# A change to a kernel

A Trainium2 kernel in raw Bass. Each change is traced through the code before it is run; then its result is given, and at the end why.

## The inputs

From the reference program:

~~~python
kernel_name = 'mk_conv_preact_d2_conv_nchw512_r4_bf2af3'
~~~

The reference program's inputs, by name, type and shape:

~~~text
x: float32 [8, 128, 16, 16]
L0_conv_sin: float32 [256, 16]
L0_conv_cos: float32 [256, 16]
L0_conv_w_qkvo: float32 [512, 128]
L0_conv_b_qkvo: float32 [512]
L0_conv_w_lepe: float32 [128, 1, 5, 5]
L0_conv_b_lepe: float32 [128]
L0_conv_w_proj: float32 [128, 128]
L0_conv_b_proj: float32 [128]
L1_conv_norm_w: float32 [128]
L1_conv_norm_b: float32 [128]
L1_conv_W_in: float32 [128, 32]
L1_conv_conv_w: float32 [64, 1, 4]
L1_conv_conv_b: float32 [64]
L1_conv_W_x: float32 [34, 64]
L1_conv_W_dt: float32 [64, 2]
L1_conv_b_dt: float32 [64]
L1_conv_A_log: float32 [64, 16]
L1_conv_D: float32 [64]
L1_conv_W_out: float32 [32, 64]
L1_conv_proj_w: float32 [128, 128]
L1_conv_proj_b: float32 [128]
L1_conv_skip_scale: float32 [1]
~~~

## The kernel

This version passes the check below. Parts that the changes do not touch are left out, as marked.

~~~python
from contextlib import ExitStack
import concourse.bass as bass
from concourse import mybir
F32 = mybir.dt.float32
BF16 = mybir.dt.bfloat16
ALU = mybir.AluOpType
ACT = mybir.ActivationFunctionType
AX_X = mybir.AxisListType.X
P = 128
B, C, H, W = 8, 128, 16, 16
T = H * W
HEADS, HD = 8, 16
Q, CM = 4, 32
DI, DS, DCONV, DTR = 64, 16, 4, 2
GROUPS, DD = 8, 8
KS, PAD = 5, 2
WP = W + 2 * PAD
ROUNDS = 9
SHIFTS = (0, 1, WP, WP + 1)
GN_EPS = LN_EPS = 1e-5
NPARTS = 3
def columns(widths):
    at, out = 0, {}
    for name, width in widths:
        out[name] = (at, width)
        at += width
    return out, at
W0, W0_COLS = columns([("wqkvo", 4 * C), ("bqkvo", 4), ("wlepe", Q * ROUNDS), ("blepe", 1), ("wproj", C),
                       ("bproj", 1), ("cos", T), ("sin", T)])
# ... lines 30 to 38 stand in the diff
            return ctx.enter_context(nc.sbuf_tensor(name, shape, dt))
        sems = {}
        def S(name):
            if name not in sems:
                sems[name] = ctx.enter_context(nc.semaphore(name))
            return sems[name]
# ... lines 45 to 52 stand in the diff
        negA0, negA = sb("negA0", [P, GROUPS]), sb("negA", [P, GROUPS])
        bout = sb("bout", [P, 1])
        pick = sb("pick", [P, 4, P], BF16)
        xg0, e_qk, r_qk = sb("xg0", [P, T]), sb("e_qk", [P, 2, T]), sb("r_qk", [P, 2, T])
        QK, kraw = sb("QK", [P, 2, T]), sb("kraw", [P, T])
        qsum, Mq, nmx, Ex, sumE, rE, ksum, Mk = (sb(n, [P, w]) for n, w in (
            ("qsum", 1), ("Mq", P), ("nmx", 1), ("Ex", T), ("sumE", 1), ("rE", 1), ("ksum", 1), ("Mk", P)))
        vS, oS = sb("vS", [P, T]), [sb(f"oS_{j}", [P, T]) for j in range(2)]
        vpad = sb("vpad", [P, WP * WP + SHIFTS[-1]])
        V4 = sb("V4", [P, Q, WP * WP])
        t1, t2 = sb("t1", [P, 2, T]), sb("t2", [P, 2, T])
        QKR = [sb(f"QKR_{j}", [P, 2, T]) for j in range(2)]
# ... lines 65 to 72 stand in the diff
        xk = [sb(f"xk_{j}", [P, T]) for j in range(2)]
        xs = [sb(f"xs_{j}", [P, 2, T]) for j in range(2)]
        zs = [sb(f"zs_{j}", [P, 2, T]) for j in range(2)]
        ab, rl, em, lnu, um1, cor, dl1 = (sb(n, [P, 2 * T]) for n in ("ab", "rl", "em", "lnu", "um1", "cor", "dl1"))
        Z = sb("Z", [P, 2, 2 * T])
        parts = [sb(f"part{i}", [P, 2, 2 * T], BF16) for i in range(NPARTS)]
# ... lines 79 to 87 left out
        F0, F1, F2, F3, Y, D = (ctx.enter_context(nc.psum_tensor(n, [P, 512], F32))
                                for n in ("F0", "F1", "F2", "F3", "Y", "D"))
# ... lines 90 to 92 left out
        def wt(name, i=0, n=None, rows=P):
            for tile, table in ((W0s, W0), (W1s, W1), (CCs, CC)):
                if name in table:
                    a, w = table[name]
                    n = w if n is None else n
                    return tile[0:rows, a + i:a + i + n]
        def wait(eng, name, count):
            if not isinstance(count, int) or count > 0:
                eng.wait_ge(S(name), count)
# ... lines 102 to 108 left out
        def periods(eng, chains, start, unit, finish):
            weights, front, mid, tail, back = chains
# ... lines 111 to 113 left out
            def period(b, j, ahead=3, behind=True):
# ... lines 115 to 123 left out
                for g in range(GROUPS):
                    seg = iter(range(SIDES * g, SIDES * (g + 1)))
                    unit(b, j, g, lambda: segment(works, next(seg)), ahead > 0)
            f, m, t, w = PROLOGUE
            run([begin(tail, 0, 0, t[0]), begin(mid, 0, 0, m[0]), begin(mid, 1, 1, m[1]), begin(front, 0, 0, f[0]),
                 begin(front, 1, 1, f[1]), begin(front, 2, 0, f[2]), begin(weights, 0, 0, w[0])], 5 * SEGMENTS)
            start()
            period(0, 0, behind=False)
            with eng.Fori(0, (B - 4) // 2) as pair:
                period(2 * pair + 1, 1)
                period(2 * pair + 2, 0)
            for left in (2, 1, 0):
                period(B - 1 - left, (B - 1 - left) % 2, ahead=left)
            finish()
            run([begin(back, B - 1, 1)], SEGMENTS)
# ... lines 139 to 145 stand in the diff
        xn_dram = nc.dram_tensor("xn_scratch", [P, DCONV - 1 + T], F32).ap()
        bc_dram = nc.dram_tensor("bc_scratch", [2, DS, 2 * 2 * T], F32).ap()
        x_dram = x.rearrange("b c h w -> c b (h w)")
        out_dram = out.rearrange("b c h w -> c b (h w)")
# ... lines 150 to 189 stand in the diff
                            p0 = 64 * half + 32 * kg
# ... lines 191 to 197 stand in the diff
                for _ in range(SIDES):
                    side()
            def weights(b, j):
                yield from ()
            periods(sp, (weights, front, mid, tail, back), lambda: None, unit, lambda: None)
            sp.wait_ge(S("stored"), 16 * B)
        @block.tensor
        def _(pe):
# ... lines 206 to 246 stand in the diff
                    nc.tensor.transpose(F0[:, P * blk:P * blk + P], QKR[j][:, 1, P * blk:P * blk + P], wt("ident"))
# ... lines 248 to 262 stand in the diff
                        wait(pe, "xl_ready", b)
                    at = 2 * (n // 3) * WP + 2 * (n % 3)
                    for q in range(Q):
                        img = V4[:, q, :].rearrange("p (h w) -> p h w", h=WP)
                        last = mm(F1[CM * q:CM * q + CM, 0:T], wpatch[:, ROUNDS * q + n, :],
# ... lines 268 to 293 stand in the diff
                    last = mm(F2[DI * half:DI * half + DI, :], wtap[:], quarters(half), start=True, stop=True)
                last.then_inc(S("xp_done"), 1)
                yield 6
                pe.wait_ge(S("xs_ready"), b + 1)
# ... lines 298 to 324 stand in the diff
                wait(pe, "decay_ready", 2 * u + half)
                mm(D[:], pick[0:NPARTS * 32, g % 4, :], R[j][:, g // 4, 0, half, :],
                   start=True, stop=True).then_inc(S("delta_bc"), 1)
            def broadcast_du(u, j, g):
                wait(pe, "b_ready", u)
                for half in range(2):
                    last = mm(DU[:, half, :], pick[0:NPARTS * 32, g % 4, :], R[j][:, g // 4, 1, half, :],
                              start=True, stop=True)
                last.then_inc(S("du_bc"), 1)
            def collect(b, g):
                pe.wait_ge(S("hc_ready"), GROUPS * b + g + 1)
                if g == 0:
                    wait(pe, "y1_ready", b)
                for half in range(2):
                    last = mm(Y[64 * half:64 * half + 64, :], wt("place", DI * g, DI),
                              hst[g % 4][:, 512 * half:512 * half + 512], start=(g == 0), stop=(g == GROUPS - 1))
                last.then_inc(S("y_summed"), 1)
# ... lines 342 to 350 stand in the diff
                ahead = g + LEAD < GROUPS or more
                side()
                if ahead:
                    if g + LEAD == GROUPS:
                        pe.wait_ge(S("regrouped"), 16 * 4 * NPARTS * (b + 2))
                    broadcast_delta(u, j2, g2, 0)
# ... lines 357 to 362 left out
                elif not isinstance(b, int) or b > 0:
                    collect(b - 1, GROUPS + g - LAG)
                side()
                if ahead:
                    broadcast_delta(u, j2, g2, 1)
            def finish():
                for g in range(GROUPS - LAG, GROUPS):
                    collect(B - 1, g)
            setup()
            periods(pe, (weights, front, mid, tail, back), start, unit, finish)
# ... lines 373 to 436 stand in the diff
                wait(act, "y1_ready", b - 1)
                af(flat(xs[j][:]), F2[:], ACT.Silu, bias=wt("convb")).then_inc(S("xs_ready"), 1)
                act.wait_ge(S("z_done"), b + 1)
# ... lines 440 to 455 stand in the diff
                nc.scalar.copy(bc[:], F2[0:2 * 2 * DS, :]).then_inc(S("bc_ready"), 1)
                yield 12
# ... lines 458 to 476 stand in the diff
                if half == 0:
                    wait(act, "h_ready", u - 3)
                act.wait_ge(S("delta_bc"), 2 * u + half + 1)
                af(dec[g % 4][:, 2 * half:2 * half + 2, 1:T], D[:].rearrange("p (q t) -> p q t", q=2)[:, :, 1:T],
                   ACT.Exp, scale=negA[:, g:g + 1]).then_inc(S("decay_ready"), 1)
            def start():
                act.wait_ge(S("negA_ready"), 1)
                for g in range(LEAD):
                    for half in range(2):
                        decay(g, g, half)
            def unit(b, j, g, side, more):
                u, g2 = GROUPS * b + g + LEAD, (g + LEAD) % GROUPS
                for half in range(2):
                    side()
                    side()
                    if g + LEAD < GROUPS or more:
# ... lines 493 to 499 stand in the diff
        @block.gpsimd
        def _(pool):
            tt = nc.gpsimd.tensor_tensor
            nc.gpsimd.memset(vpad[:], 0.0).then_inc(S("vpad_zero"), 1)
            for j in range(2):
                nc.gpsimd.memset(XN[j][:, 0:DCONV - 1], 0.0).then_inc(S("borders_zero"), 1)
            for tile in dec:
# ... lines 507 to 532 stand in the diff
                side()
                side()
                u = GROUPS * b + g
                pool.wait_ge(S("h_ready"), u + 1)
                if g == 0:
                    pool.wait_ge(S("bc_copied"), 16 * 2 * (b + 1))
                tt(hst[g % 4][:], hst[g % 4][:], flat(Cs[j][:]), ALU.mult).then_inc(S("hc_ready"), 1)
                side()
                side()
            def weights(b, j):
                yield from ()
            periods(pool, (weights, front, mid, tail, back), lambda: None, unit, lambda: None)
        @block.vector
# ... lines 546 to 691 stand in the diff
                                       op0=ALU.add, op1=ALU.add).then_inc(S("f3_read"), 1)
            def times_b(b, u, j, g):
                dve.wait_ge(S("du_bc"), u + 1)
                if g == 0:
                    dve.wait_ge(S("bc_copied"), 16 * 2 * (b + 1))
                wait(dve, "h_ready", u - 1)
                v.tensor_tensor(bin_[g % 2][:], flat(DU[:]), flat(Bs[j][:]), ALU.mult).then_inc(S("b_ready"), 1)
            def unit(b, j, g, side, more):
                u = GROUPS * b + g
                if g + 1 < GROUPS:
# ... lines 702 to 708 left out
                wait(dve, "y_summed", u - 3)
                v.tensor_tensor_scan(hst[g % 4][:], flat(dec[g % 4][:]), bin_[g % 2][:], 0.0,
                                     ALU.mult, ALU.add).then_inc(S("h_ready"), 1)
# ... lines 712 to 714 left out
            periods(dve, (weights, front, mid, tail, back), lambda: times_b(0, 0, 0, 0), unit, lambda: None)
def kernel(**inputs):
# ... lines 717 to 729 left out
    wlepe = np.zeros((2, 2, CM, Q, 3, 3), f)
    w5 = np.zeros((C, 6, 6), f)
    w5[:, :KS, :KS] = a["L0_conv_w_lepe"][:, 0]
    wlepe[:] = w5.reshape(Q, CM, 3, 2, 3, 2).transpose(3, 5, 1, 0, 2, 4)
    wlepe = wlepe.reshape(P, Q * ROUNDS)
    w0 = pack(W0, W0_COLS, {
        "wqkvo": a["L0_conv_w_qkvo"].T, "bqkvo": a["L0_conv_b_qkvo"].reshape(4, C).T,
        "wlepe": wlepe, "blepe": col(a["L0_conv_b_lepe"]),
# ... lines 738 to 741 left out
    wz = np.zeros((DCONV, CM, DI), f)
    wz[DCONV - 1] = W_in[DI:].T
    for qq in range(2):
        for half in range(2):
            c, m = slice(CM * (2 * qq + half), CM * (2 * qq + half) + CM), slice(DI * half, DI * half + DI)
            wout[m, qq, c] = W_out.T
    wbc = np.zeros((2, DI, 2, 2 * DS), f)
    for half in range(2):
        wbc[half, :, half] = W_x[DTR:].T
    wbc = wbc.reshape(P, 2 * 2 * DS)
    both = lambda v: np.concatenate([v, v], 0)
    w1 = pack(W1, W1_COLS, {
        "lnw": col(a["L1_conv_norm_w"]), "lnb": col(a["L1_conv_norm_b"]), "wxp": np.tile(W_in[:DI].T, (DCONV, 1)), "wz": wz.reshape(P, DI),
        "convw": np.repeat(a["L1_conv_conv_w"][:, 0, :].T, CM, 0),
# ... lines 756 to 758 left out
        "alog": a["L1_conv_A_log"].reshape(GROUPS, DD * DS).T, "D": col(both(a["L1_conv_D"])), "wout": wout,
# ... lines 760 to 762 left out
    ident = np.eye(P, dtype=f)
    head = (c[:, None] // HD == c[None] // HD).astype(f)
    rot = np.zeros((P, P), f)
    rot[c[1::2], c[0::2]] = -1
    rot[c[0::2], c[1::2]] = 1
    pick = np.zeros((NPARTS, 32, 4, P), f)
    place = np.zeros((P, GROUPS, DI), f)
    for g in range(GROUPS):
        place[c, g, DD * g + c // DS] = 1
    for s in range(4):
        pick[:, DD * s + c // DS, s, c] = 1
    cc = pack(CC, CC_COLS, {
        "ident": ident, "head": head, "headq": head * f(HD ** -0.5 / T), "rot": rot,
        "group": (c[:, None] // 4 == c[None] // 4).astype(f) / 4,
        "groupsum": (c[:, None] // 4 == c[None] // 4).astype(f) / (4 * T), "center": ident - f(1 / C),
        "mean": np.full((P, P), 1 / C, f), "zeps": np.full((P, 1), 1e-6, f),
        "half": (c[:, None] // DI == c[None] // DI).astype(f), "eps": np.full((P, 1), LN_EPS, f),
        "ident32": ident[:, :CM] + ident[:, CM:2 * CM] + ident[:, 2 * CM:3 * CM] + ident[:, 3 * CM:],
        "pick": pick.reshape(NPARTS * 32, 4 * P), "place": place})
    nc = bacc.Bacc("TRN2", target_bir_lowering=False, num_devices=1)
    arrays, args = {}, []
    for name, v in (("x", a["x"]), ("w0", w0), ("w1", w1), ("cc", cc)):
        arrays[name] = np.ascontiguousarray(v)
        args.append(nc.dram_tensor(name, v.shape, mybir.dt.from_np(v.dtype), kind="ExternalInput").ap())
    out = nc.dram_tensor("out", (B, C, H, W), F32, kind="ExternalOutput").ap()
# ... lines 788 to 790 left out
~~~

## The check

Each version is built for the chip and then run in the instruction-level simulator with its race detector on. The run must end, and the outputs must be finite and agree with the reference within bounds. A version can fail by a data race, a semaphore race, a deadlock, NaN or inf, wrong values, a read of memory that it has not written, or a refusal by the build. The simulator fills memory that was never written with NaN and refuses most reads of bytes that still belong to an earlier tile. The race detector takes semaphore waits and drains, with what follows from them, as order. Queue order serves between TensorE's matmuls and transposes, except in the row-tile case below; on another engine it does not order a compute instruction's write after an earlier compute instruction's read, whatever the distance. It also counts as data races, when nothing orders them, two engines on one PSUM bank and 32-partition quadrant, reads included; two matmuls from different row tiles of one tiling mode into one bank and quadrant; and two Pool instructions in which different Q7 cores both read or both write the same 16 partitions, the cores being counted from each operand's start partition. A wait on an engine's compute instruction covers its earlier compute instructions. Most reads of SBUF or PSUM bytes last written under another tensor's name are refused, padding included.

## Change 1, to the kernel above

~~~diff
--- before.py
+++ after.py
@@ -30,9 +30,9 @@
 W1, W1_COLS = columns([("lnw", 1), ("lnb", 1), ("wxp", DI), ("wz", DI), ("convw", DI), ("convb", 1),
                        ("wBC", 2 * 2 * DS), ("wdt_in", P), ("wdt_out", P), ("bdt", 1), ("alog", GROUPS), ("D", 1),
                        ("wout", 2 * P), ("pw", C), ("pb", 1), ("skip", 1)])
-CC, CC_COLS = columns([("group", P), ("ident", P), ("head", P), ("headq", P), ("rot", P), ("groupsum", P),
-                       ("center", P), ("mean", P), ("half", P), ("eps", 1), ("zeps", 1),
-                       ("pick", 4 * P), ("place", GROUPS * DI), ("ident32", CM)])
+CC, CC_COLS = columns([("group", P), ("ident", P), ("head", P), ("headq", P), ("rot", P), ("groupsum", P), ("center", P),
+                       ("mean", P), ("half", P), ("eps", 1), ("zeps", 1), ("pick", 4 * P), ("place", GROUPS * DI),
+                       ("ident32", CM)])
 def block_kernel(nc, x, w0, w1, cc, out):
     with ExitStack() as ctx:
         def sb(name, shape, dt=F32):
@@ -45,8 +45,8 @@
         X = sb("X", [P, B, T])
         W0s, W1s, CCs = sb("W0s", [P, W0_COLS]), sb("W1s", [P, W1_COLS]), sb("CCs", [P, CC_COLS])
         gst, gmv, gin = sb("gst", [P, B, 6]), sb("gmv", [P, B, 2]), sb("gin", [P, B, 2])
-        gavg, gnv, gln, grs, gnm = (sb(n, [P, B, w]) for n, w in
-                                    (("gavg", 2), ("gnv", 1), ("gln", 1), ("grs", 1), ("gnm", 1)))
+        gavg, gnv, gln, grs, gsq = (sb(n, [P, B, w]) for n, w in
+                                    (("gavg", 2), ("gnv", 1), ("gln", 1), ("grs", 1), ("gsq", 1)))
         wpatch = sb("wpatch", [P, Q * ROUNDS, CM])
         wtap = sb("wtap", [P, DI])
         wdt = sb("wdt", [P, P])
@@ -65,8 +65,8 @@
         lz, zS = sb("lz", [P, T]), [sb(f"zS_{j}", [P, T]) for j in range(2)]
         KVT, KVM = sb("KVT", [P, 4, P]), [sb(f"KVM_{j}", [P, P]) for j in range(2)]
         u1, u2, u3 = sb("u1", [P, T]), sb("u2", [P, T]), sb("u3", [P, T])
-        x1sq, gi, ga, nv, lnv, rs, nm = (sb(n, [P, w]) for n, w in (
-            ("x1sq", T), ("gi", 2), ("ga", 2), ("nv", 1), ("lnv", 1), ("rs", 1), ("nm", 1)))
+        x1sq, gi, ga, nv, lnv, rs = (sb(n, [P, w]) for n, w in (
+            ("x1sq", T), ("gi", 2), ("ga", 2), ("nv", 1), ("lnv", 1), ("rs", 1)))
         xg, sq, lr, rr, xl = (sb(n, [P, T]) for n in ("xg", "sq", "lr", "rr", "xl"))
         XN = [sb(f"XN_{j}", [P, DCONV - 1 + T]) for j in range(2)]
         XN4 = sb("XN4", [P, Q, T])
@@ -139,7 +139,7 @@
         SIDES = 4
         SEGMENTS = SIDES * GROUPS
         IDLE = 100 * SEGMENTS
-        PROLOGUE = ((0, 32, 64), (32, 64), (64,), (32,))
+        PROLOGUE = ((0, 36, 67), (37, 66), (66,), (2,))
         LAG = 1
         LEAD = 2
         v_dram = nc.dram_tensor("v_scratch", [P, WP * WP + SHIFTS[-1]], F32).ap()
@@ -150,40 +150,43 @@
         block = ctx.enter_context(nc.Block())
         @block.sync
         def _(sp):
-            sp.dma_start(X[:, 0:B // 2, :], x_dram[:, 0:B // 2, :]).then_inc(S("x_loaded"), 16)
+            sp.dma_start(X[:, 0:1, :], x_dram[:, 0:1, :]).then_inc(S("x0_loaded"), 16)
             sp.dma_start(CCs[:, 0:P], cc[:, 0:P]).then_inc(S("group_loaded"), 16)
-            sp.dma_start(CCs[:, P:], cc[:, P:]).then_inc(S("cc_loaded"), 16)
+            cc_split = CC["pick"][0]
+            sp.dma_start(CCs[:, P:cc_split], cc[:, P:cc_split]).then_inc(S("cc_loaded"), 16)
+            sp.dma_start(X[:, 1:, :], x_dram[:, 1:, :]).then_inc(S("x_loaded"), 16)
+            sp.dma_start(CCs[:, cc_split:], cc[:, cc_split:]).then_inc(S("w1_loaded"), 16)
             sp.dma_start(W1s[:], w1).then_inc(S("w1_loaded"), 16)
             def front(b, j):
-                yield 14
+                yield 5
                 sp.wait_ge(S("vpad_ready"), b + 1)
                 sp.dma_start(v_dram, vpad[:]).then_inc(S("v_out"), 16)
-                yield 16
+                yield 22
                 sp.wait_ge(S("v_out"), 16 * (b + 1))
                 for n, off in enumerate(SHIFTS):
                     sp.dma_start(V4[CM * n:CM * n + CM, :, :],
                                  v_dram[:, off:off + WP * WP].rearrange("(q c) n -> c q n", q=Q)).then_inc(
                                      S("v_shifted"), 16)
             def mid(b, j):
-                yield 30
+                yield 23
                 sp.wait_ge(S("xn_ready"), b + 1)
                 sp.dma_start(xn_dram, XN[j][:]).then_inc(S("xn_out"), 16)
-                yield 30
+                yield 31
                 sp.wait_ge(S("xn_out"), 16 * (b + 1))
                 for k in range(DCONV):
                     sp.dma_start(XN4[CM * k:CM * k + CM, :, :],
                                  xn_dram[:, k:k + T].rearrange("(q c) t -> c q t", q=Q)).then_inc(S("xn_shifted"), 16)
             def tail(b, j):
-                yield 10
+                yield 5
                 sp.wait_ge(S("bc_ready"), b + 1)
                 sp.dma_start(bc_dram.rearrange("w s (h n) -> h (w s) n", h=2), bc[:]).then_inc(S("bc_out"), 16)
-                yield 12
+                yield 11
                 sp.wait_ge(S("bc_out"), 16 * (b + 1))
                 for which, copies in enumerate((Bs[j], Cs[j])):
                     sp.dma_start(flat(copies[:]), bc_dram[which].unsqueeze(0).broadcast_to(
                         [DD, DS, 2 * 2 * T])).then_inc(S("bc_copied"), 16)
                 for i in range(NPARTS):
-                    yield (12, 14, 16)[i]
+                    yield (14, 20, 21)[i]
                     sp.wait_ge(S(f"part{i}_ready"), b + 1)
                     for half in range(2):
                         for kg in range(2):
@@ -191,7 +194,7 @@
                             sp.dma_start(R[j][32 * i:32 * i + 32, kg, :, half, :],
                                          parts[i][p0:p0 + 32, :, :]).then_inc(S("regrouped"), 16)
             def back(b, j):
-                yield 28
+                yield 29
                 sp.wait_ge(S("f3_read"), b + 2)
                 sp.dma_start(out_dram[:, bass.ds(b, 1), :], X[:, bass.ds(b, 1), :]).then_inc(S("stored"), 16)
             def unit(b, j, g, side, more):
@@ -206,41 +209,47 @@
             mm = nc.tensor.matmul
             def setup():
                 pe.wait_ge(S("group_loaded"), 16)
-                pe.wait_ge(S("gin_ready"), 1)
-                mm(F0[:, 0:2 * B], wt("group"), gin[:].rearrange("p b s -> p (b s)"),
+                averages(0, 0, 1, F0)
+                pe.wait_ge(S("cc_loaded"), 16)
+                pe.wait_ge(S("wqkvo_loaded"), 16)
+            def averages(k, lo, hi, bank):
+                pe.wait_ge(S("gin_ready"), k + 1)
+                mm(bank[:, 0:2 * (hi - lo)], wt("group"), gin[:, lo:hi, :].rearrange("p b s -> p (b s)"),
                    start=True, stop=True).then_inc(S("gavg_done"), 1)
-                pe.wait_ge(S("cc_loaded"), 16)
+            def weights(b, j):
+                yield 0
+                averages(1, 1, B, F3)
+                yield 0
+                pe.wait_ge(S("gavg_ready"), 2)
                 pe.wait_ge(S("w0_loaded"), 16)
-            def weights(b, j):
-                yield 0
-                pe.wait_ge(S("w1_loaded"), 16)
+                pe.wait_ge(S("w1_loaded"), 32)
                 mm(F3[:, 0:P], wt("wdt_in", rows=DTR), wt("wdt_out", rows=DTR), start=True, stop=True)
                 mm(F3[:, P:P + 1], wt("pw"), wt("lnb"), start=True, stop=True).then_inc(S("wprod_done"), 1)
             def front(b, j):
-                yield 0
+                yield 3
                 pe.wait_ge(S("xg0_ready"), b + 1)
                 wait(pe, "kvm_ready", b)
                 for i in range(2):
                     last = mm(F0[:, T * i:T * i + T], wt("wqkvo", C * i, C), xg0[:], start=True, stop=True)
                 last.then_inc(S("qk_done"), 1)
-                yield 4
+                yield 7
                 pe.wait_ge(S("qk_act"), 2 * b + 2)
                 for i in range(2):
                     last = mm(F0[:, T * i:T * i + T], wt("wqkvo", C * (2 + i), C), xg0[:], start=True, stop=True)
                 last.then_inc(S("vo_done"), 1)
-                yield 8
+                yield 12
                 pe.wait_ge(S("k_ready"), b + 1)
                 pe.wait_ge(S("mq_ready"), b + 1)
                 pe.wait_ge(S("o_ready"), b + 1)
                 mm(F0[:, 0:T], Mq[:], kraw[:], start=True, stop=True).then_inc(S("eff_done"), 1)
-                yield 16
+                yield 20
                 pe.wait_ge(S("kk_ready"), b + 1)
                 mm(F0[:], wt("rot"), flat(QK[:]), start=True, stop=True).then_inc(S("rot_done"), 1)
-                yield 20
+                yield 24
                 pe.wait_ge(S("mk_ready"), b + 1)
                 pe.wait_ge(S("t2_ready"), b + 1)
                 mm(F0[:, 0:T], Mk[:], QK[:, 0, :], start=True, stop=True).then_inc(S("den_done"), 1)
-                yield 22
+                yield 28
                 pe.wait_ge(S("rope_ready"), b + 1)
                 pe.wait_ge(S("lz_ready"), b + 1)
                 for blk in range(2):
@@ -248,15 +257,14 @@
                     last = nc.tensor.transpose(F0[:, 2 * P + P * blk:3 * P + P * blk], vS[:, P * blk:P * blk + P],
                                                wt("ident"))
                 last.then_inc(S("kvT_done"), 1)
-                yield 26
+                yield 30
                 pe.wait_ge(S("kvT_ready"), b + 1)
                 for blk in range(2):
                     last = mm(F0[:, 0:P], KVT[:, blk, :], KVT[:, 2 + blk, :], start=(blk == 0), stop=(blk == 1))
                 last.then_inc(S("kv_done"), 1)
             def mid(b, j):
                 for n in range(ROUNDS):
-                    if n % 3 == 0:
-                        yield (0, 0, 2)[n // 3]
+                    yield (0, 0, 0, 3, 3, 3, 4, 4, 5)[n]
                     if n == 0:
                         pe.wait_ge(S("weights_ready"), 1)
                         pe.wait_ge(S("v_shifted"), 16 * len(SHIFTS) * (b + 1))
@@ -268,26 +276,26 @@
                                   img[:, at // WP:at // WP + H, at % WP:at % WP + W],
                                   start=(n == 0), stop=(n == ROUNDS - 1))
                 last.then_inc(S("lepe_done"), 1)
-                yield 2
+                yield 5
                 pe.wait_ge(S("kvm_ready"), b + 1)
                 pe.wait_ge(S("rope_ready"), b + 1)
                 mm(F1[:, T:2 * T], KVM[j][:], QKR[j][:, 0, :], start=True, stop=True).then_inc(S("res_done"), 1)
-                yield 8
+                yield 7
                 pe.wait_ge(S("u3_ready"), b + 1)
                 mm(F1[:, 0:T], wt("wproj"), u3[:], start=True, stop=True).then_inc(S("proj_done"), 1)
-                yield 14
+                yield 13
                 pe.wait_ge(S("gi_ready"), b + 1)
                 mm(F1[:, T:T + 2], wt("groupsum"), gi[:], start=True, stop=True).then_inc(S("g2_done"), 1)
-                yield 20
+                yield 19
                 pe.wait_ge(S("xg_ready"), b + 1)
                 mm(F1[:, 0:T], wt("center"), xg[:], start=True, stop=True).then_inc(S("xc_done"), 1)
-                yield 24
+                yield 20
                 pe.wait_ge(S("sq_ready"), b + 1)
                 mm(F1[:, T:2 * T], wt("mean"), sq[:], start=True, stop=True).then_inc(S("var_done"), 1)
             def quarters(half):
                 return XN4[:].rearrange("p (a h) t -> p a h t", h=2)[:, :, half, :]
             def tail(b, j):
-                yield 4
+                yield 5
                 pe.wait_ge(S("xn_shifted"), 16 * DCONV * (b + 1))
                 wait(pe, "bc_ready", b)
                 for half in range(2):
@@ -298,27 +306,27 @@
                 for half in range(2):
                     last = mm(F2[DI * half:DI * half + DI, :], wt("wz"), quarters(half), start=True, stop=True)
                 last.then_inc(S("z_done"), 1)
-                yield 8
+                yield 7
                 pe.wait_ge(S("f3_read"), 1)
                 pe.wait_ge(S("zs_ready"), b + 1)
                 mm(F2[:], wdt[:], flat(xs[j][:]), start=True, stop=True).then_inc(S("dt_done"), 1)
-                yield 10
+                yield 8
                 pe.wait_ge(S("abs_ready"), b + 1)
                 mm(F2[0:2 * 2 * DS, :], wt("wBC"), flat(xs[j][:]), start=True, stop=True).then_inc(S("bc_done"), 1)
             def back(b, j):
-                yield 6
+                yield 8
                 pe.wait_ge(S("y2_ready"), b + 1)
                 pe.wait_ge(S("f3_read"), b + 1)
                 for qq in range(2):
                     last = mm(F3[:, 0:T], wt("wout", P * qq, P), y2[:, qq, :], start=(qq == 0), stop=(qq == 1))
                 last.then_inc(S("wout_done"), 1)
-                yield 10
+                yield 12
                 pe.wait_ge(S("y3_ready"), b + 1)
                 mm(F3[:, 0:T], wt("center"), y3[:], start=True, stop=True).then_inc(S("xc2_done"), 1)
-                yield 14
+                yield 16
                 pe.wait_ge(S("sq2_ready"), b + 1)
                 mm(F3[:, T:2 * T], wt("mean"), sq2[:], start=True, stop=True).then_inc(S("var2_done"), 1)
-                yield 20
+                yield 24
                 pe.wait_ge(S("xl2_ready"), b + 1)
                 mm(F3[:, 0:T], wt("pw"), xl2[:], start=True, stop=True).then_inc(S("proj2_done"), 1)
             def broadcast_delta(u, j, g, half):
@@ -342,9 +350,9 @@
             def start():
                 pe.wait_ge(S("regrouped"), 16 * 4 * NPARTS)
                 for g in range(LEAD):
-                    for half in range(2):
-                        broadcast_delta(g, 0, g, half)
+                    broadcast_delta(g, 0, g, 0)
                     broadcast_du(g, 0, g)
+                    broadcast_delta(g, 0, g, 1)
             def unit(b, j, g, side, more):
                 u, g2 = GROUPS * b + g + LEAD, (g + LEAD) % GROUPS
                 j2 = j if g + LEAD < GROUPS else 1 - j
@@ -373,64 +381,83 @@
         @block.scalar
         def _(act):
             af = nc.scalar.activation
-            act.dma_start(X[:, B // 2:, :], x_dram[:, B // 2:, :]).then_inc(S("x2_loaded"), 16)
-            act.dma_start(W0s[:], w0).then_inc(S("w0_loaded"), 16)
+            w0_split = W0["wlepe"][0]
+            act.dma_start(W0s[:, 0:w0_split], w0[:, 0:w0_split]).then_inc(S("wqkvo_loaded"), 16)
+            act.dma_start(W0s[:, w0_split:], w0[:, w0_split:]).then_inc(S("w0_loaded"), 16)
             def setup():
                 nc.scalar.preload_act_table_set("natural_log_exp_and_others")
                 act.wait_ge(S("cc_loaded"), 16)
-                act.wait_ge(S("gnv_ready"), 1)
-                af(gln[:], gnv[:], ACT.Ln, bias=wt("eps"), scale=-1.0).then_inc(S("gln_ready"), 1)
-                act.wait_ge(S("gln_ready"), 1)
-                af(grs[:], gln[:], ACT.Exp, scale=-0.5).then_inc(S("grs_ready"), 1)
-                act.wait_ge(S("w0_loaded"), 16)
+                deviations(0, 0, 1)
+                act.wait_ge(S("wqkvo_loaded"), 16)
                 act.wait_ge(S("vpad_zero"), 1)
                 act.wait_ge(S("borders_zero"), 6)
+            def deviations(k, lo, hi):
+                act.wait_ge(S("gnv_ready"), k + 1)
+                af(gln[:, lo:hi, :], gnv[:, lo:hi, :], ACT.Ln, bias=wt("eps"), scale=-1.0).then_inc(S("gln_ready"), 1)
+                act.wait_ge(S("gln_ready"), k + 1)
+                af(grs[:, lo:hi, :], gln[:, lo:hi, :], ACT.Exp, scale=-0.5).then_inc(S("grs_ready"), 1)
             def front(b, j):
-                yield 2
+                yield 4
                 act.wait_ge(S("qk_done"), b + 1)
                 for i in range(2):
                     bias, src = wt("bqkvo", i, 1), F0[:, T * i:T * i + T]
                     af(e_qk[:, i, :], src, ACT.Exp, bias=bias)
                     af(r_qk[:, i, :], src, ACT.Relu, bias=bias).then_inc(S("qk_act"), 1)
-                yield 6
+                yield 10
+                act.wait_ge(S("q_ready"), b + 1)
+                af(Mq[:], wt("headq"), ACT.Copy, scale=qsum[:]).then_inc(S("mq_ready"), 1)
+                yield 10
                 act.wait_ge(S("vo_done"), b + 1)
                 wait(act, "lepe_done", b)
                 af(vpad[:, 0:WP * WP].rearrange("p (h w) -> p h w", h=WP)[:, PAD:PAD + H, PAD:PAD + W],
                    F0[:, 0:T].rearrange("p (h w) -> p h w", h=H),
                    ACT.Identity, bias=wt("bqkvo", 2, 1)).then_inc(S("vpad_ready"), 1)
+                yield 10
                 af(vS[:], F0[:, 0:T], ACT.Identity, bias=wt("bqkvo", 2, 1))
+                yield 10
                 wait(act, "u3_ready", b - 1)
                 af(oS[j][:], F0[:, T:2 * T], ACT.Identity, bias=wt("bqkvo", 3, 1)).then_inc(S("o_ready"), 1)
-                yield 12
+                yield 16
                 act.wait_ge(S("nmx_ready"), b + 1)
                 af(Ex[:], F0[:, 0:T], ACT.Exp, bias=nmx[:], accum_out=sumE[:]).then_inc(S("exp_eff"), 1)
-                yield 20
+                yield 18
+                act.wait_ge(S("kk_ready"), b + 1)
+                af(Mk[:], wt("head"), ACT.Copy, scale=ksum[:]).then_inc(S("mk_ready"), 1)
+                yield 24
                 act.wait_ge(S("den_done"), b + 1)
                 wait(act, "u1_ready", b - 1)
                 af(lz[:], F0[:, 0:T], ACT.Ln, bias=wt("zeps")).then_inc(S("lz_ready"), 1)
+                yield 29
                 act.wait_ge(S("lz_ready"), b + 1)
                 af(zS[j][:], lz[:], ACT.Exp, scale=-1.0).then_inc(S("zS_ready"), 1)
-                yield 24
+                yield 29
                 act.wait_ge(S("kvT_done"), b + 1)
                 nc.scalar.copy(flat(KVT[:]), F0[:]).then_inc(S("kvT_ready"), 1)
             def mid(b, j):
-                yield 12
+                yield 13
                 act.wait_ge(S("x1_ready"), b + 1)
                 af(x1sq[:].unsqueeze(1), X[:, bass.ds(b, 1), :], ACT.Square, accum_out=gi[:, 1:2]).then_inc(
                     S("gi_ready"), 1)
-                yield 16
+                yield 17
                 act.wait_ge(S("nv_ready"), b + 1)
                 af(lnv[:], nv[:], ACT.Ln, bias=wt("eps"), scale=-1.0).then_inc(S("lnv_ready"), 1)
+                yield 17
                 act.wait_ge(S("lnv_ready"), b + 1)
                 af(rs[:], lnv[:], ACT.Exp, scale=-0.5).then_inc(S("rs_ready"), 1)
-                yield 22
+                yield 18
                 act.wait_ge(S("xc_done"), b + 1)
                 af(sq[:], F1[:, 0:T], ACT.Square).then_inc(S("sq_ready"), 1)
-                yield 26
+                yield 21
                 act.wait_ge(S("var_done"), b + 1)
                 af(lr[:], F1[:, T:2 * T], ACT.Ln, bias=wt("eps")).then_inc(S("lr_ready"), 1)
+                yield 23
                 act.wait_ge(S("lr_ready"), b + 1)
                 af(rr[:], lr[:], ACT.Exp, scale=-0.5).then_inc(S("rr_ready"), 1)
+                yield 31
+                act.wait_ge(S("xl_ready"), b + 1)
+                wait(act, "z_done", b)
+                wait(act, "xk_ready", b - 1)
+                af(XN[j][:, DCONV - 1:], xl[:], ACT.Identity, bias=wt("lnb")).then_inc(S("xn_ready"), 1)
             def tail(b, j):
                 yield 6
                 act.wait_ge(S("xp_done"), b + 1)
@@ -440,16 +467,21 @@
                 wait(act, "y2_ready", b - 1)
                 af(flat(zs[j][:]), F2[:], ACT.Silu).then_inc(S("zs_ready"), 1)
                 nc.scalar.preload_act_table_set("natural_log_exp_and_others")
-                yield 8
+                yield 7
                 act.wait_ge(S("dt_done"), b + 1)
                 wait(act, "delta_ready", b)
                 af(rl[:], F2[:], ACT.Relu, bias=wt("bdt"))
                 af(ab[:], F2[:], ACT.Abs, bias=wt("bdt")).then_inc(S("abs_ready"), 1)
+                yield 7
                 act.wait_ge(S("abs_ready"), b + 1)
                 af(em[:], ab[:], ACT.Exp, scale=-1.0).then_inc(S("em_ready"), 1)
+                yield 8
                 act.wait_ge(S("em_ready"), b + 1)
+                wait(act, "cor_ready", b)
+                af(um1[:], em[:], ACT.Identity, bias=1.0).then_inc(S("um1_ready"), 1)
+                yield 8
                 af(lnu[:], em[:], ACT.Ln, bias=1.0).then_inc(S("lnu_ready"), 1)
-                yield 10
+                yield 9
                 act.wait_ge(S("bc_done"), b + 1)
                 wait(act, "bc_copied", 16 * 2 * b)
                 wait(act, "hc_ready", GROUPS * (b - 1))
@@ -458,19 +490,20 @@
                 act.wait_ge(S("z_delta"), b + 1)
                 wait(act, "regrouped", 16 * 4 * NPARTS * b)
                 nc.scalar.copy(parts[0][:], Z[:]).then_inc(S("part0_ready"), 1)
-                yield 14
+                yield 15
                 act.wait_ge(S("rem_ready"), b + 1)
                 nc.scalar.copy(parts[1][:], Z[:]).then_inc(S("part1_ready"), 1)
-                yield 30
+                yield 31
                 wait(act, "y3_ready", b - 1)
                 af(xk[j][:], XN[j][:, DCONV - 1:], ACT.Copy, scale=wt("skip")).then_inc(S("xk_ready"), 1)
             def back(b, j):
-                yield 12
+                yield 14
                 act.wait_ge(S("xc2_done"), b + 1)
                 af(sq2[:], F3[:, 0:T], ACT.Square).then_inc(S("sq2_ready"), 1)
-                yield 16
+                yield 17
                 act.wait_ge(S("var2_done"), b + 1)
                 af(lr2[:], F3[:, T:2 * T], ACT.Ln, bias=wt("eps")).then_inc(S("lr2_ready"), 1)
+                yield 21
                 act.wait_ge(S("lr2_ready"), b + 1)
                 af(rr2[:], lr2[:], ACT.Exp, scale=-0.5).then_inc(S("rr2_ready"), 1)
             def decay(u, g, half):
@@ -493,7 +526,10 @@
                         decay(u, g2, half)
             def weights(b, j):
                 yield 0
-                act.wait_ge(S("w1_loaded"), 16)
+                deviations(1, 1, B)
+                yield 0
+                act.wait_ge(S("w0_loaded"), 16)
+                act.wait_ge(S("w1_loaded"), 32)
                 af(negA0[:], wt("alog"), ACT.Exp).then_inc(S("expA"), 1)
             setup()
             periods(act, (weights, front, mid, tail, back), start, unit, lambda: None)
@@ -507,26 +543,29 @@
                 nc.gpsimd.memset(tile[:, :, 0:1], 0.0).then_inc(S("borders_zero"), 1)
             pool.wait_ge(S("w0_loaded"), 16)
             def front(b, j):
-                yield 16
+                yield 19
                 pool.wait_ge(S("kk_ready"), b + 1)
                 tt(t1[:], QK[:], wt("cos").unsqueeze(1).broadcast_to([P, 2, T]), ALU.mult).then_inc(S("t1_ready"), 1)
-                yield 18
+                yield 25
                 pool.wait_ge(S("t1_ready"), b + 1)
                 pool.wait_ge(S("t2_ready"), b + 1)
                 wait(pool, "res_done", b - 1)
                 tt(QKR[j][:], t1[:], t2[:], ALU.add).then_inc(S("rope_ready"), 1)
             def mid(b, j):
-                yield 6
+                yield 4
                 pool.wait_ge(S("u2_ready"), b + 1)
                 pool.wait_ge(S("o_ready"), b + 1)
                 tt(u3[:], u2[:], oS[j][:], ALU.mult).then_inc(S("u3_ready"), 1)
             def tail(b, j):
-                yield 16
+                yield 15
+                pool.wait_ge(S("part0_ready"), b + 1)
+                tt(Z[:], Z[:], parts[0][:], ALU.subtract).then_inc(S("rem_ready"), 1)
+                yield 17
                 pool.wait_ge(S("rem_ready"), b + 1)
                 pool.wait_ge(S("part1_ready"), b + 1)
                 tt(parts[2][:], Z[:], parts[1][:], ALU.subtract).then_inc(S("part2_ready"), 1)
             def back(b, j):
-                yield 6
+                yield 4
                 pool.wait_ge(S("y1_ready"), b + 1)
                 tt(y2[:], y1[:], zs[j][:], ALU.mult).then_inc(S("y2_ready"), 1)
             def unit(b, j, g, side, more):
@@ -546,146 +585,144 @@
         def _(dve):
             v = nc.vector
             def setup():
-                for b in range(B):
-                    if b % (B // 2) == 0:
-                        dve.wait_ge(S(("x_loaded", "x2_loaded")[b // (B // 2)]), 16)
+                statistics(0, 0, 1, F0)
+                dve.wait_ge(S("cc_loaded"), 16)
+                dve.wait_ge(S("borders_zero"), 6)
+            def statistics(k, lo, hi, bank):
+                for b in range(lo, hi):
+                    dve.wait_ge(S(("x0_loaded", "x_loaded")[k]), 16)
                     v.bn_stats(gst[:, b, :], X[:, b, :]).then_inc(S("gst_ready"), 1)
-                for b in range(B):
+                for b in range(lo, hi):
                     dve.wait_ge(S("gst_ready"), b + 1)
                     v.bn_aggr(gmv[:, b, :], gst[:, b, :]).then_inc(S("gmv_ready"), 1)
-                dve.wait_ge(S("gmv_ready"), B)
-                v.tensor_tensor(gnm[:], gmv[:, :, 0:1], gmv[:, :, 0:1], ALU.mult).then_inc(S("gsq_ready"), 1)
-                v.tensor_copy(gin[:, :, 0:1], gmv[:, :, 0:1])
-                dve.wait_ge(S("gsq_ready"), 1)
-                v.tensor_tensor(gin[:, :, 1:2], gnm[:], gmv[:, :, 1:2], ALU.add).then_inc(S("gin_ready"), 1)
-                dve.wait_ge(S("gavg_done"), 1)
-                v.tensor_copy(gavg[:].rearrange("p b s -> p (b s)"), F0[:, 0:2 * B]).then_inc(S("gavg_ready"), 1)
-                dve.wait_ge(S("gavg_ready"), 1)
-                v.tensor_tensor(gnm[:], gavg[:, :, 0:1], gavg[:, :, 0:1], ALU.mult).then_inc(S("gsq_ready"), 1)
-                dve.wait_ge(S("gsq_ready"), 2)
-                v.tensor_tensor(gnv[:], gnm[:], gavg[:, :, 1:2], ALU.subtract).then_inc(S("gnv_ready"), 1)
-                dve.wait_ge(S("grs_ready"), 1)
-                v.scalar_tensor_tensor(out=gnm[:], in0=gavg[:, :, 0:1], scalar=-1.0, in1=grs[:], op0=ALU.mult,
-                                       op1=ALU.mult).then_inc(S("gnm_ready"), 1)
-                dve.wait_ge(S("borders_zero"), 6)
-                dve.wait_ge(S("gnm_ready"), 1)
+                dve.wait_ge(S("gmv_ready"), hi)
+                means = gmv[:, lo:hi, 0:1]
+                v.tensor_tensor(gsq[:, lo:hi, :], means, means, ALU.mult).then_inc(S("gsq_ready"), 1)
+                v.tensor_copy(gin[:, lo:hi, 0:1], means)
+                dve.wait_ge(S("gsq_ready"), 2 * k + 1)
+                v.tensor_tensor(gin[:, lo:hi, 1:2], gsq[:, lo:hi, :], gmv[:, lo:hi, 1:2], ALU.add).then_inc(
+                    S("gin_ready"), 1)
+                dve.wait_ge(S("gavg_done"), k + 1)
+                v.tensor_copy(gavg[:, lo:hi, :].rearrange("p b s -> p (b s)"), bank[:, 0:2 * (hi - lo)]).then_inc(
+                    S("gavg_ready"), 1)
+                dve.wait_ge(S("gavg_ready"), k + 1)
+                averages = gavg[:, lo:hi, 0:1]
+                v.tensor_tensor(gsq[:, lo:hi, :], averages, averages, ALU.mult).then_inc(S("gsq_ready"), 1)
+                dve.wait_ge(S("gsq_ready"), 2 * k + 2)
+                v.tensor_tensor(gnv[:, lo:hi, :], gsq[:, lo:hi, :], gavg[:, lo:hi, 1:2], ALU.subtract).then_inc(
+                    S("gnv_ready"), 1)
             def weights(b, j):
                 yield 0
+                statistics(1, 1, B, F3)
+                yield 0
                 dve.wait_ge(S("w0_loaded"), 16)
-                dve.wait_ge(S("w1_loaded"), 16)
+                dve.wait_ge(S("w1_loaded"), 32)
                 v.tensor_tensor(wpatch[:], wt("ident32").unsqueeze(1).broadcast_to([P, Q * ROUNDS, CM]),
                                 wt("wlepe").unsqueeze(2).broadcast_to([P, Q * ROUNDS, CM]), ALU.mult)
+                yield 0
                 v.tensor_tensor(wtap[:], wt("wxp"), wt("convw"), ALU.mult)
+                yield 0
                 v.tensor_copy(pick[:].rearrange("p a m -> p (a m)"), wt("pick")).then_inc(S("weights_ready"), 1)
-                yield 1
+                yield 0
                 dve.wait_ge(S("wprod_done"), 1)
                 v.tensor_tensor(wdt[:], F3[:, 0:P], wt("half"), ALU.mult)
                 v.tensor_tensor(bout[:], F3[:, P:P + 1], wt("pb"), ALU.add).then_inc(S("f3_read"), 1)
-                yield 2
+                yield 0
                 dve.wait_ge(S("expA"), 1)
                 v.tensor_scalar(negA[:], negA0[:], -1.0, None, ALU.mult).then_inc(S("negA_ready"), 1)
             def front(b, j):
-                yield 0
+                yield 3
+                dve.wait_ge(S("grs_ready"), 1 if isinstance(b, int) and b == 0 else 2)
                 wait(dve, "vo_done", b)
-                v.tensor_scalar(xg0[:].unsqueeze(1), X[:, bass.ds(b, 1), :], grs[:, bass.ds(b, 1), :],
-                                gnm[:, bass.ds(b, 1), :], ALU.mult, ALU.add).then_inc(S("xg0_ready"), 1)
-                yield 2
+                v.tensor_scalar(xg0[:].unsqueeze(1), X[:, bass.ds(b, 1), :], gavg[:, bass.ds(b, 1), 0:1],
+                                grs[:, bass.ds(b, 1), :], ALU.subtract, ALU.mult).then_inc(S("xg0_ready"), 1)
+                yield 4
                 dve.wait_ge(S("qk_act"), 2 * b + 2)
                 v.scalar_tensor_tensor(out=QK[:, 0, :], in0=e_qk[:, 0, :], scalar=1.0, in1=r_qk[:, 0, :],
                                        op0=ALU.min, op1=ALU.add, accum_out=qsum[:]).then_inc(S("q_ready"), 1)
+                yield 6
                 v.scalar_tensor_tensor(out=kraw[:], in0=e_qk[:, 1, :], scalar=1.0, in1=r_qk[:, 1, :],
                                        op0=ALU.min, op1=ALU.add).then_inc(S("k_ready"), 1)
-                dve.wait_ge(S("q_ready"), b + 1)
-                v.tensor_scalar(Mq[:], wt("headq"), qsum[:], None, ALU.mult).then_inc(S("mq_ready"), 1)
-                yield 10
+                yield 15
                 dve.wait_ge(S("eff_done"), b + 1)
                 v.tensor_reduce(nmx[:], F0[:, 0:T], AX_X, ALU.max, negate=True).then_inc(S("nmx_ready"), 1)
-                yield 14
+                yield 19
                 dve.wait_ge(S("exp_eff"), b + 1)
                 v.reciprocal(rE[:], sumE[:]).then_inc(S("rE_ready"), 1)
+                yield 19
                 dve.wait_ge(S("rE_ready"), b + 1)
                 dve.wait_ge(S("k_ready"), b + 1)
                 v.scalar_tensor_tensor(out=QK[:, 1, :], in0=Ex[:], scalar=rE[:], in1=kraw[:],
                                        op0=ALU.mult, op1=ALU.mult, accum_out=ksum[:]).then_inc(S("kk_ready"), 1)
-                dve.wait_ge(S("kk_ready"), b + 1)
-                v.tensor_scalar(Mk[:], wt("head"), ksum[:], None, ALU.mult).then_inc(S("mk_ready"), 1)
-                yield 18
+                yield 22
                 dve.wait_ge(S("rot_done"), b + 1)
                 v.tensor_tensor(t2[:], F0[:].rearrange("p (a t) -> p a t", a=2),
                                 wt("sin").unsqueeze(1).broadcast_to([P, 2, T]), ALU.mult).then_inc(S("t2_ready"), 1)
-                yield 28
+                yield 31
                 dve.wait_ge(S("kv_done"), b + 1)
                 wait(dve, "res_done", b - 1)
                 v.tensor_tensor(KVM[j][:], F0[:, 0:P], wt("head"), ALU.mult).then_inc(S("kvm_ready"), 1)
             def mid(b, j):
-                yield 4
+                yield 7
                 dve.wait_ge(S("res_done"), b + 1)
                 dve.wait_ge(S("zS_ready"), b + 1)
                 v.tensor_tensor(u1[:], F1[:, T:2 * T], zS[j][:], ALU.mult).then_inc(S("u1_ready"), 1)
+                yield 7
                 dve.wait_ge(S("lepe_done"), b + 1)
                 dve.wait_ge(S("u1_ready"), b + 1)
                 v.scalar_tensor_tensor(out=u2[:], in0=F1[:, 0:T], scalar=wt("blepe"), in1=u1[:],
                                        op0=ALU.add, op1=ALU.add).then_inc(S("u2_ready"), 1)
-                yield 10
+                yield 9
                 dve.wait_ge(S("proj_done"), b + 1)
                 xb = X[:, bass.ds(b, 1), :]
                 v.scalar_tensor_tensor(out=xb, in0=F1[:, 0:T].unsqueeze(1), scalar=wt("bproj"), in1=xb,
                                        op0=ALU.add, op1=ALU.add, accum_out=gi[:, 0:1]).then_inc(S("x1_ready"), 1)
-                yield 14
+                yield 15
                 dve.wait_ge(S("g2_done"), b + 1)
                 v.tensor_copy(ga[:], F1[:, T:T + 2]).then_inc(S("ga_ready"), 1)
+                yield 17
                 dve.wait_ge(S("ga_ready"), b + 1)
                 v.scalar_tensor_tensor(out=nv[:], in0=ga[:, 0:1], scalar=ga[:, 0:1], in1=ga[:, 1:2],
                                        op0=ALU.mult, op1=ALU.subtract).then_inc(S("nv_ready"), 1)
-                yield 18
+                yield 19
                 dve.wait_ge(S("rs_ready"), b + 1)
-                v.tensor_scalar(nm[:], ga[:, 0:1], rs[:], -1.0, ALU.mult, ALU.mult).then_inc(S("nm_ready"), 1)
-                dve.wait_ge(S("nm_ready"), b + 1)
                 wait(dve, "xc_done", b)
-                v.tensor_scalar(xg[:].unsqueeze(1), X[:, bass.ds(b, 1), :], rs[:], nm[:], ALU.mult,
-                                ALU.add).then_inc(S("xg_ready"), 1)
-                yield 28
+                v.tensor_scalar(xg[:].unsqueeze(1), X[:, bass.ds(b, 1), :], ga[:, 0:1], rs[:], ALU.subtract,
+                                ALU.mult).then_inc(S("xg_ready"), 1)
+                yield 24
                 dve.wait_ge(S("rr_ready"), b + 1)
                 v.scalar_tensor_tensor(out=xl[:], in0=F1[:, 0:T], scalar=wt("lnw"), in1=rr[:],
                                        op0=ALU.mult, op1=ALU.mult).then_inc(S("xl_ready"), 1)
-                dve.wait_ge(S("xl_ready"), b + 1)
-                wait(dve, "xk_ready", b - 1)
-                wait(dve, "z_done", b)
-                v.tensor_scalar(XN[j][:, DCONV - 1:], xl[:], wt("lnb"), None, ALU.add).then_inc(S("xn_ready"), 1)
             def tail(b, j):
                 yield 10
-                dve.wait_ge(S("em_ready"), b + 1)
-                v.tensor_scalar(um1[:], em[:], 1.0, None, ALU.add).then_inc(S("um1_ready"), 1)
                 dve.wait_ge(S("um1_ready"), b + 1)
                 v.scalar_tensor_tensor(out=cor[:], in0=um1[:], scalar=1.0, in1=em[:],
                                        op0=ALU.subtract, op1=ALU.subtract).then_inc(S("cor_ready"), 1)
+                yield 11
                 dve.wait_ge(S("cor_ready"), b + 1)
                 dve.wait_ge(S("lnu_ready"), b + 1)
                 v.tensor_tensor(dl1[:], lnu[:], cor[:], ALU.subtract).then_inc(S("dl1_ready"), 1)
-                yield 12
+                yield 11
                 dve.wait_ge(S("dl1_ready"), b + 1)
                 wait(dve, "part2_ready", b)
                 v.tensor_tensor(Z[:, 0, :], dl1[:], rl[:], ALU.add).then_inc(S("delta_ready"), 1)
+                yield 13
                 dve.wait_ge(S("delta_ready"), b + 1)
                 v.tensor_tensor(Z[:, 1, :], Z[:, 0, :], flat(xs[j][:]), ALU.mult).then_inc(S("z_delta"), 1)
-                yield 14
-                dve.wait_ge(S("z_delta"), b + 1)
-                dve.wait_ge(S("part0_ready"), b + 1)
-                v.tensor_tensor(Z[:], Z[:], parts[0][:], ALU.subtract).then_inc(S("rem_ready"), 1)
             def back(b, j):
                 yield 4
                 dve.wait_ge(S("y_summed"), GROUPS * (b + 1))
                 v.scalar_tensor_tensor(out=flat(y1[:]), in0=flat(xs[j][:]), scalar=wt("D"), in1=Y[:],
                                        op0=ALU.mult, op1=ALU.add).then_inc(S("y1_ready"), 1)
-                yield 8
+                yield 11
                 dve.wait_ge(S("wout_done"), b + 1)
                 dve.wait_ge(S("xk_ready"), b + 1)
                 v.tensor_tensor(y3[:], xk[j][:], F3[:, 0:T], ALU.add).then_inc(S("y3_ready"), 1)
-                yield 18
+                yield 23
                 dve.wait_ge(S("rr2_ready"), b + 1)
                 v.scalar_tensor_tensor(out=xl2[:], in0=F3[:, 0:T], scalar=wt("lnw"), in1=rr2[:],
                                        op0=ALU.mult, op1=ALU.mult).then_inc(S("xl2_ready"), 1)
-                yield 22
+                yield 27
                 dve.wait_ge(S("proj2_done"), b + 1)
                 xb = X[:, bass.ds(b, 1), :]
                 v.scalar_tensor_tensor(out=xb, in0=F3[:, 0:T].unsqueeze(1), scalar=bout[:], in1=xb,
~~~

### Trace

1. Hunks in order.
- `CC` is only reformatted.
- `gnm` becomes `gsq`; `nm` is dropped.
- `PROLOGUE` offsets change.
- SP: `X` is split into batch 0 (`x0_loaded`) and batches 1 to 7 (`x_loaded`). `CCs` is split at `pick`, and its tail increments `w1_loaded`, which now ends at 32. Yields change.
- PE: `averages` runs twice (F0, then F3); new waits `wqkvo_loaded`, `gavg_ready` 2, `w1_loaded` 32. Yields change; `start` is reordered.
- ACT: `W0s` is split at `wlepe`; `deviations` runs twice. The writes of `Mq`, `Mk`, `XN[j]`, `um1` move here.
- Pool: gains `Z -= parts[0]`.
- DVE: `statistics` runs twice, its setup waits on `cc_loaded`, `xg0` and `xg` use subtract then multiply, and five operations leave.

2. Loads. `pick` starts at 9·128+2 = 1154. `pick`, `place` and `ident32` now arrive under `w1_loaded`. Two DMAs share it, and all three printed waits in the `weights` chains ask for 32, the full count. DVE reads `ident32` and `pick` after that wait; PE reads `place` in `collect`, after its `weights`. `wqkvo_loaded` covers columns 0 to 515: `wqkvo` and `bqkvo`. DVE reads `sin` only at `yield 22`, after its `weights` waited on `w0_loaded`, provided `weights` comes first (step 4). Pool waits on `w0_loaded` at its start.

3. Statistics counts. k=0: `gst_ready` 1, `gmv_ready` 1, `gsq_ready` 1 and 2. k=1: b runs 1 to 7, waits `gst_ready` b+1 up to 8, `gmv_ready` 8, `gsq_ready` 3 and 4. All match. F3: PE writes `F3[:, 0:14]`, DVE reads it after `gavg_done` 2, and PE overwrites it only after `gavg_ready` 2. `gnv[:, 1:8]` feeds ACT after `gnv_ready` 2; `front` waits on `grs_ready` 1 for batch 0 and 2 otherwise. F0: the first `qk` matmul follows `xg0_ready`, which follows DVE's copy out of F0.

4. Prologue placement. The code of `begin`, `run` and `segment` is left out. Taking each offset as a start segment, `weights` starts at 2, and front 0 has its first yields at 3 (PE, DVE) and 4 (ACT). So each engine runs setup, `weights`, then front 0. The chain DVE `gin_ready` 2, PE `gavg_done` 2, DVE `gavg_ready` 2, PE `wprod_done`, DVE `f3_read`, with ACT `expA` after `gnv_ready` 2, has no cycle.

5. `Mq` on ACT. Is the write ordered after PE's read in batch b−1? `q_ready` b+1 follows `qk_act` 2b+2, which follows `qk_done` b+1, a PE instruction later than `eff_done` b. Closed. Does DVE overwrite `qsum` in b+1 before ACT's read in b? That write follows `qk_done` b+2, and PE had waited on `mq_ready` b+1 before then. `headq` is covered by ACT's `cc_loaded` wait. Positions: DVE 4, ACT 10, PE 12.

6. `Mk` on ACT. The write waits on `kk_ready` b+1, which follows `exp_eff`, `nmx_ready` and `eff_done` b+1, hence PE's `den_done` b. `ksum` is rewritten after `eff_done` b+2, later than PE's wait on `mk_ready` b+1. The positions need a look: ACT waits at `yield 18` for an increment that DVE makes at `yield 19`. DVE at 19 needs only `exp_eff`, raised by ACT at 16. A cycle needs a DVE wait, placed before that increment, on ACT work placed after the `Mk` wait.

7. That window in steady state. ACT work in segment 18 or 19 after or beside `Mk`: mid 18 (`sq`), and `decay`. DVE waits up to front 19: mid 17 `ga_ready`, mid 19 `rs_ready` (ACT 17), and the scans. On ACT the unit is `side(); side(); decay(half 0); side(); side(); decay(half 1)`, so for g=4 (segments 16 to 19) segment 18 lies between the two decays of u+2. DVE's scan of unit u needs decays issued two units earlier. `times_b` for u+1 needs `du_bc` from PE; lines 357 to 362 and 702 to 708 are left out. PE's printed `broadcast_delta(…, 0)` waits on `decay_ready` 2u+half, the half-1 decay of the previous unit, issued before segment 16. Only `broadcast_delta(…, 1)` and later depend on half 0, issued before 18. The printed lines give no cycle here.

8. Pool's `u3`. Pool waits on `u2_ready` b+1 at mid `yield 4`, while DVE produces it at mid `yield 7`. Pool's unit is two sides, the `hst` multiply, two sides. So in g=1 segment 4 precedes Pool's multiply for u = 8b+1, and `hc_ready` 8b+2 now needs DVE at segment 7. DVE at 7 needs `res_done` (PE 5). PE's `collect` with LAG=1 in g=1 needs `hc_ready` 8b+1, from Pool's g=0 multiply, which precedes segment 4. `hc_ready` 8b+2 is needed by PE in g=2, from segment 8 on. DVE up to 7 needs tail/back/front items at 3, 4, 6 and scans with `y_summed` u−3. Pool's back 4 needs `y1_ready` (DVE 4). No cycle. `u3` against PE's previous read: `u2_ready` follows `res_done`, later than `proj_done` b.

9. `XN[j]` on ACT at mid 31. It waits on `xl_ready`, `z_done` b, `xk_ready` b−1, as the removed DVE version did. SP waits on `xn_ready` at 23, earlier than 31; SP's items between are back 29 and its own later DMAs, and ACT at 31 needs none of them. SP's read of `XN[j]` two batches back is covered through `xn_out`, `xn_shifted` and `z_done` b. Now the read of `xl`: DVE rewrites it in b+1 after `rr_ready` b+2, raised by ACT after the `XN` write of b; a wait on an engine's compute instruction covers its earlier compute instructions. Closed.

10. `um1` on ACT. It waits on `em_ready` b+1 and `cor_ready` b, which orders it after DVE's read. `bias=1.0` is already an immediate form here. `em` is rewritten in b+1 after `delta_ready` b+1, and ACT's own reads are covered by waiting on later ACT increments such as `abs_ready`. DVE's `cor` read of `em` follows `um1_ready`.

11. `Z` on Pool. The subtract waits on `part0_ready`, which follows `z_delta` and ACT's read of `Z`. All operands start at partition 0 in SBUF, so each core keeps its own partitions; the next Pool read waits on `rem_ready`. DVE rewrites `Z` after `part2_ready` b, which follows `part1_ready`. ACT rewrites `parts[0]` after `regrouped`, which follows `part2_ready`. Positions: ACT 12, Pool 15, ACT 15, Pool 17.

12. PSUM neighbours. F0: ACT's `vS` and `oS` reads precede `o_ready`; the `lz` read precedes `lz_ready`. F1: `u1` follows `res_done`, the last PE write; `nm`'s removal drops only a same-engine wait, and `ga` is covered by `rs_ready`. `ga` is now read at 19, and rewritten after `g2_done` b+2, which follows PE's wait on `xg_ready`. In `start`, `broadcast_du(0)` needs no wait, `broadcast_du(1)` needs `b_ready` 1 from DVE's start, and each `broadcast_delta` alternates with ACT's decays.

13. Prologue overlap: tail 0 at 66 needs `xn_shifted` from SP's mid 0 at 37+31 = 68, with PE's tail at 71. Front 1 at 36 follows front 0's end at 31. Arithmetic: (x−mean)·rstd equals the old form.

14. No fault follows from the printed lines. The riskiest new access is Pool's in-place write of `Z`, closed by `pool.wait_ge(S("part0_ready"), b + 1)`. The remaining exposure is a deadlock from the early waits of steps 7 and 8, through unit lines left out. The forecast is a pass.

Verdict before the run: it passes the check (chance of passing: 66 in 100).

### Result

The version passed the check.

## Why change 1 passed

A near version failed with a semaphore race:

~~~text
SemaphoreRace: DVE (I-2681) waits for semaphore $100 x_loaded >= 16, which can be met by SP (I-52) (incremented it to 16) and also by SP (I-55) (incremented it to 32): on hardware the wait may pass after either.
~~~

From that version to this one:

~~~diff
--- before.py
+++ after.py
@@ -151,5 +151,5 @@
         @block.sync
         def _(sp):
-            sp.dma_start(X[:, 0:1, :], x_dram[:, 0:1, :]).then_inc(S("x_loaded"), 16)
+            sp.dma_start(X[:, 0:1, :], x_dram[:, 0:1, :]).then_inc(S("x0_loaded"), 16)
             sp.dma_start(CCs[:, 0:P], cc[:, 0:P]).then_inc(S("group_loaded"), 16)
             cc_split = CC["pick"][0]
@@ -457,4 +457,5 @@
                 act.wait_ge(S("xl_ready"), b + 1)
                 wait(act, "z_done", b)
+                wait(act, "xk_ready", b - 1)
                 af(XN[j][:, DCONV - 1:], xl[:], ACT.Identity, bias=wt("lnb")).then_inc(S("xn_ready"), 1)
             def tail(b, j):
@@ -590,5 +591,5 @@
             def statistics(k, lo, hi, bank):
                 for b in range(lo, hi):
-                    dve.wait_ge(S("x_loaded"), 16 * (k + 1))
+                    dve.wait_ge(S(("x0_loaded", "x_loaded")[k]), 16)
                     v.bn_stats(gst[:, b, :], X[:, b, :]).then_inc(S("gst_ready"), 1)
                 for b in range(lo, hi):
~~~

The most fragile place is the split load of `X`. SP issues the batch 0 DMA and the DMA for `X[:, 1:, :]` with no wait between them, so both are in flight together. The kernel holds because each has its own semaphore, and `dve.wait_ge(S(("x0_loaded", "x_loaded")[k]), 16)` waits for the full count of exactly one DMA.

In the near version both DMAs incremented `x_loaded`, and `statistics` waited for `16 * (k + 1)`. For k=0 that is 16 of a final 32. The message names this: DVE (I-2681) can be released by SP (I-52) or by SP (I-55). These are likely the batch 0 load and the load of batches 1 to 7. The repair also adds `wait(act, "xk_ready", b - 1)` before the write of `XN[j]`; the message does not concern that line.

The rule stands in the message and in the Trainium skill, "DMA: Bandwidth & Descriptors", and the two agree. The DMA engines finish independently, so on a shared semaphore a later DMA's early completions can fill the count before the earlier data has landed. `bn_stats` could then read batch 0 stale on a chip (not run).

`w1_loaded` is shared by two DMAs, but all three printed waits ask for 32, which needs both complete. The pass is a simulator result and settles nothing about the chip.

The trace in hindsight. Step 2 applied the deciding rule only to `w1_loaded`, with its count of 32. No step tested why `x0_loaded` is separate; step 1 only lists it.

Step 10 holds where it says "`em` is rewritten in b+1 after `delta_ready` b+1". That write is in batch b+1, where ACT waits for `delta_ready` b+1, so the count holds; its cover "later ACT increments such as `abs_ready`" also holds.

Step 7 holds where it says "Only `broadcast_delta(…, 1)` and later depend on half 0". `collect` sits earlier but waits on `hc_ready`, so this stands too. Step 8 is loose where it lists "tail/back/front items at 3, 4, 6" for DVE: DVE's printed tail first yields at 10.

Steps 4, 7, 8 and 13 rested on the left-out `begin`, `run`, `segment` and unit lines. The run settles the deadlock doubt of steps 7 and 8 for the simulator only.

To carry over. When one load is split into several DMAs in flight together, check that each wait either has a semaphore owned by one DMA or asks for the total of all DMAs sharing it, apart from those ordered after the wait or after the DMAs that it counts. With two DMAs in flight together, a partial count such as 16 of 32 does not show which data has landed.
